# Rework of the projection schedule: late z groups made inside their own stage, q and k groups spread one per step, and new numbering, bank and wait helpers on all three engines

A Trainium2 kernel in raw Bass, reviewed for correctness before it was run.

## The reference

~~~python
import numpy as np
import jax
import jax.numpy as jnp
def _softmax(x, axis=-1):
    return jax.nn.softmax(x, axis=axis)
def _gelu(x):
    return jax.nn.gelu(x, approximate=True)
def _silu(x):
    return jax.nn.silu(x)
def _sigmoid(x):
    return jax.nn.sigmoid(x)
def _layernorm(x, axis=-1, eps=1e-05):
    m = jnp.mean(x, axis=axis, keepdims=True)
    v = jnp.var(x, axis=axis, keepdims=True)
    return (x - m) / jnp.sqrt(v + eps)
def _scatter_add(tgt, idx, src, axis=0):
    return tgt.at[idx].add(src)
def _segment_sum(src, seg, n):
    return jax.ops.segment_sum(src, seg, n)
kernel_name = 'mk_adj_seq_d1_adj_r2_2829be'
def setup_inputs(seed: int=0):
    np.random.seed(seed)
    _w = jnp.asarray
    def _rec_inputs():
        import jax
        import jax.numpy as jnp
        _gk = jax.random.key(seed)
        x = 7.22e-05 + 1 * jax.random.normal(jax.random.fold_in(_gk, 1), (8, 1024, 256), jnp.float32)
        _a = jax.random.bernoulli(jax.random.fold_in(_gk, 2), 0.00390625, (8, 1024, 1024))
        adj = _a.astype(jnp.int32)
        return (x, adj)
    x, adj = _rec_inputs()
    def _L0_gnn_setup():
        import jax, jax.numpy as jnp
        import numpy as np
        B, N, E, FF, L = (8, 1024, 256, 128, 2)
        LN_EPS = 1e-05
        SCALE = float(np.sqrt(FF))
        def layer_norm(x, g, b):
            m = jnp.mean(x, axis=-1, keepdims=True)
            v = jnp.mean(jnp.square(x - m), axis=-1, keepdims=True)
            return (x - m) * jax.lax.rsqrt(v + LN_EPS) * g + b
        key = jax.random.key(seed)
        ks = jax.random.split(key, 9)
        s = 0.02
        node_fts = jax.random.normal(ks[0], (B, N, E), jnp.float32)
        rel_edges = jax.random.randint(ks[1], (B, N, N), 0, 2, jnp.int32)
        Wq = jax.random.normal(ks[2], (L, FF, E), jnp.float32) * s
        bq = jnp.zeros((L, FF), jnp.float32)
        Wk = jax.random.normal(ks[3], (L, FF, E), jnp.float32) * s
        bk = jnp.zeros((L, FF), jnp.float32)
        Wc = jax.random.normal(ks[4], (L, E, E), jnp.float32) * s
        ln_g = jnp.ones((L, E), jnp.float32)
        ln_b = jnp.zeros((L, E), jnp.float32)
        return {'node_fts': node_fts, 'rel_edges': rel_edges, 'Wq': Wq, 'bq': bq, 'Wk': Wk, 'bk': bk, 'Wc': Wc, 'ln_g': ln_g, 'ln_b': ln_b}
    _L0_gnn_all = _L0_gnn_setup()
    _L0_gnn_in = {k: v for k, v in _L0_gnn_all.items() if k in ('Wq', 'bq', 'Wk', 'bk', 'Wc', 'ln_g', 'ln_b')}
    del _L0_gnn_all
    return {'x': x, 'adj': adj, 'L0_gnn_Wq': _L0_gnn_in['Wq'], 'L0_gnn_bq': _L0_gnn_in['bq'], 'L0_gnn_Wk': _L0_gnn_in['Wk'], 'L0_gnn_bk': _L0_gnn_in['bk'], 'L0_gnn_Wc': _L0_gnn_in['Wc'], 'L0_gnn_ln_g': _L0_gnn_in['ln_g'], 'L0_gnn_ln_b': _L0_gnn_in['ln_b']}
def reference(x, adj, L0_gnn_Wq, L0_gnn_bq, L0_gnn_Wk, L0_gnn_bk, L0_gnn_Wc, L0_gnn_ln_g, L0_gnn_ln_b):
    import jax
    import jax.numpy as jnp
    def _L0_gnn_ref(node_fts, rel_edges, Wq, bq, Wk, bk, Wc, ln_g, ln_b):
        import jax, jax.numpy as jnp
        import numpy as np
        B, N, E, FF, L = (8, 1024, 256, 128, 2)
        LN_EPS = 1e-05
        SCALE = float(np.sqrt(FF))
        def layer_norm(x, g, b):
            m = jnp.mean(x, axis=-1, keepdims=True)
            v = jnp.mean(jnp.square(x - m), axis=-1, keepdims=True)
            return (x - m) * jax.lax.rsqrt(v + LN_EPS) * g + b
        x = node_fts
        mask = rel_edges == 0
        for k in range(L):
            q = jnp.einsum('bnd,fd->bnf', x, Wq[k]) + bq[k]
            kk = jnp.einsum('bnd,fd->bnf', x, Wk[k]) + bk[k]
            scores = jnp.einsum('bof,bif->boi', q, kk) / SCALE
            scores = jnp.where(mask, -10000000000.0, scores)
            attn = jax.nn.softmax(scores, axis=2)
            attn = jnp.where(mask, 0.0, attn)
            ctx = jnp.einsum('boi,bid->bod', attn, x)
            ctx = jnp.einsum('bnd,ed->bne', ctx, Wc[k])
            x = layer_norm(x + ctx, ln_g[k], ln_b[k])
        return x
    x = _L0_gnn_ref(x, adj, L0_gnn_Wq, L0_gnn_bq, L0_gnn_Wk, L0_gnn_bk, L0_gnn_Wc, L0_gnn_ln_g, L0_gnn_ln_b)
    return x
_drawn_inputs = setup_inputs
def setup_inputs(seed=0):
    import zlib
    import numpy as np
    out = dict(_drawn_inputs(seed))
    spreads = {'L0_gnn_bq': (0.0, 0.8),
     'L0_gnn_bk': (0.0, 0.8),
     'L0_gnn_ln_g': (1.0, 0.2),
     'L0_gnn_ln_b': (0.0, 0.1)}
    factors = {'L0_gnn_Wq': 2.953, 'L0_gnn_Wk': 2.811}
    for name, (base, spread) in spreads.items():
        noise = np.random.default_rng([zlib.crc32(name.encode()), seed]).standard_normal(out[name].shape)
        drawn = base * np.exp(spread * noise) if base else spread * noise
        out[name] = jnp.asarray(drawn.astype(out[name].dtype))
    for name, factor in factors.items():
        out[name] = (out[name] * factor).astype(out[name].dtype)
    return out
~~~

## The kernel before

This version passed the check below.

~~~python
import concourse.bass as bass
from concourse import mybir
from contextlib import ExitStack
def gnn_kernel(nc, x, adj, wq, bq, wk, bk, wc, ln_g, ln_b, out):
    fp32 = mybir.dt.float32
    fp32r = mybir.dt.float32r
    bf16 = mybir.dt.bfloat16
    int32 = mybir.dt.int32
    ALU = mybir.AluOpType
    ACT = mybir.ActivationFunctionType
    P = 128
    NG, N, D = x.shape
    L, F, _ = wq.shape
    TILES = N // P
    DT = D // P
    PAIRS = NG // 2
    HALF = N // 2
    BANK = 512
    STAGES = 2 * L
    STEPS = STAGES * TILES
    EPS = 1e-5
    PENALTY = -1e30
    SCALE = float(F) ** 0.5
    NO_EDGE = -PENALTY / SCALE / 2
    SCHEDULE = [[("xT", 0)], [("xT", 1)], [("q", 0), ("k", 0)], [("xT", 2), ("z", 0)],
                [("z", 1)], [("xT", 3), ("z", 2)], [("q", 1), ("k", 1)], [("z", 3)]]
    ORDER = [group for step in SCHEDULE for group in step]
    GROUPS = len(ORDER)
    FIRST_ORDER = [("wqk", 0), ("xT", 0), ("xT", 1), ("xT", 2), ("xT", 3), ("wc", 0), ("q", 0), ("k", 0), ("k", 1),
                   ("q", 1), ("z", 0), ("z", 1), ("z", 2), ("z", 3), ("wqk", 1), ("wc", 1)]
    AHEAD = 10
    ADJ_RING = 4
    RING = 4
    x_v = x.rearrange("g (j a p) d -> g j p a d", p=P, a=2)
    out_v = out.rearrange("g (j a p) d -> g j p a d", p=P, a=2)
    adj_v = adj.rearrange("g (t p) i -> g t p i", p=P)
    ctx = ExitStack()
    with ctx:
        def sb(name, shape, dt=fp32):
            return ctx.enter_context(nc.sbuf_tensor(name, shape, dt))
        def pb(name, shape):
            return ctx.enter_context(nc.psum_tensor(name, shape, fp32))
        def sem(name):
            return ctx.enter_context(nc.semaphore(name))
        def split(name, shape):
            return sb(name + "_high", shape, fp32r), sb(name + "_low", shape, fp32r)
        ident = sb("ident", [P, P])
        wq_in = sb("wq_in", [P, L, D])
        wk_in = sb("wk_in", [P, L, D])
        wc_in = sb("wc_in", [P, L, DT, D])
        bq_sb = sb("bq_sb", [P, L])
        bk_sb = sb("bk_sb", [P, L])
        gain = sb("gain", [P, L, D])
        shift = sb("shift", [P, L, D])
        minus_half = sb("minus_half", [P, 1])
        eps = sb("eps", [P, 1])
        wqk = [split(f"wqk{k}", [P, 2, DT * F]) for k in range(L)]
        wcT = [split(f"wcT{k}", [P, DT, D]) for k in range(L)]
        nodes = [sb(f"nodes{s}", [P, TILES, D]) for s in range(2)]
        penalty = [sb(f"penalty{s}", [P, TILES, N], bf16) for s in range(2)]
        adj_in = sb("adj_in", [P, ADJ_RING, N], int32)
        xT = split("xT", [P, DT, N])
        q = [split(f"q{s}", [P, N]) for s in range(2)]
        k = [split(f"k{s}", [P, N]) for s in range(2)]
        z = [sb(f"z{s}", [P, TILES, 2, D], fp32r) for s in range(2)]
        probs = [sb(f"probs{s}", [P, N]) for s in range(2)]
        pT = [split(f"pT{s}", [P, TILES, P]) for s in range(2)]
        neg_max = sb("neg_max", [P, RING])
        row_sum = sb("row_sum", [P, RING])
        inverse = sb("inverse", [P, RING])
        weight = sb("weight", [P, RING])
        part = sb("part", [P, D])
        y = sb("y", [P, RING, D])
        stats = sb("stats", [P, RING, 6])
        moments = sb("moments", [P, RING, 2])
        var_eps = sb("var_eps", [P, 1])
        rstd = sb("rstd", [P, 1])
        normed = sb("normed", [P, D])
        centred = sb("centred", [P, D])
        scores_ps = pb("scores_ps", [P, N])
        pT_ps = pb("pT_ps", [P, N])
        ctx_ps = [pb(f"ctx_ps{s}", [P, BANK]) for s in range(2)]
        proj_ps = [pb(f"proj_ps{s}", [P, BANK]) for s in range(2)]
        wqk_arrived = sem("wqk_arrived")
        wc_arrived = sem("wc_arrived")
        biases_in = sem("biases_in")
        vectors_in = sem("vectors_in")
        constants = sem("constants")
        x_in = [[sem(f"x_in{s}{j}") for j in range(TILES // 2)] for s in range(2)]
        stored = [[sem(f"stored{s}{j}") for j in range(TILES // 2)] for s in range(2)]
        adj_arrived = [sem(f"adj_arrived{r}") for r in range(ADJ_RING)]
        penalties = sem("penalties")
        proj_made = sem("proj_made")
        proj_high = sem("proj_high")
        proj_split = sem("proj_split")
        scores_made = sem("scores_made")
        masked = sem("masked")
        probs_made = sem("probs_made")
        pT_made = sem("pT_made")
        pT_high = sem("pT_high")
        pT_split = sem("pT_split")
        ctx_made = sem("ctx_made")
        inverted = sem("inverted")
        weighted = sem("weighted")
        part_made = sem("part_made")
        y_made = sem("y_made")
        stats_made = sem("stats_made")
        moments_made = sem("moments_made")
        norm_step = sem("norm_step")
        nodes_made = sem("nodes_made")
        block = ctx.enter_context(nc.Block())
        def dest(group, s, part):
            kind, j = group
            if kind == "wqk":
                return wqk[j][part][:, :, :]
            if kind == "wc":
                return wcT[j][part][:, :, :]
            if kind == "xT":
                return xT[part][:, :, 2 * P * j:2 * P * (j + 1)]
            if kind == "z":
                return z[s % 2][:, 2 * j:2 * j + 2, part, :]
            return {"q": q, "k": k}[kind][s % 2][part][:, HALF * j:HALF * (j + 1)]
        def bank(s, n):
            return (proj_ps + ctx_ps)[n % 4] if s == 0 and n < AHEAD else proj_ps[n % 2]
        def bank_free(s, n):
            return n - 3 if s == 0 and n < AHEAD else n - 1
        def bank_as(s, n, group):
            ps = bank(s, n)[:, :]
            return ps.rearrange("p (a c) -> p a c", a=2) if group[0] not in ("q", "k") else ps
        def first_group(p, s):
            return p * (STAGES * GROUPS) + (len(FIRST_ORDER) + (s - 1) * GROUPS if s else 0)
        def place(s, group):
            return (FIRST_ORDER if s == 0 else ORDER).index(group)
        FIRST = range(TILES)
        BODY = range(TILES, STEPS + TILES)
        def exists(p, last, u):
            return u >= 0 and not (last and u >= STEPS)
        @block.sync
        def _(sp):
            def load_adj(graph, t, r):
                sp.dma_start(adj_in[:, r, :], adj_v[graph, t]).then_inc(adj_arrived[r], 16)
            def load_x(graph, s, j):
                sp.dma_start(nodes[s][:, 2 * j:2 * j + 2, :], x_v[graph, j]).then_inc(x_in[s][j], 16)
            def step(p, last, g):
                s, t = g // TILES, g % TILES
                for side in range(2):
                    j, odd = divmod(g - TILES * (2 + side) - 5, 2)
                    if odd == 0 and 0 <= j < TILES // 2:
                        sp.wait_ge(nodes_made, p * STEPS + (TILES * (2 + side) + 2 * j + 2))
                        sp.dma_start(out_v[p * 2 + side, j],
                                     nodes[side][:, 2 * j:2 * j + 2, :]).then_inc(stored[side][j], 16)
                    if odd == 1 and 0 <= j < TILES // 2 and not last:
                        sp.wait_ge(stored[side][j], p * 16 + 16)
                        load_x(p * 2 + (2 + side), side, j)
                if s == 4 and not last and t < ADJ_RING:
                    sp.wait_ge(penalties, p * 16 + (24 + t + 1))
                    load_adj(p * 2 + 3, ADJ_RING + t, t)
                if s == 1 and not last and t < ADJ_RING:
                    sp.wait_ge(penalties, p * 16 + (12 + t + 1))
                    load_adj(p * 2 + 2, t, t)
                if s == 3 and not last:
                    sp.wait_ge(penalties, p * 16 + (16 + t + 1))
                    load_adj(p * 2 + (2 if t < ADJ_RING else 3), (ADJ_RING + t) % TILES, t % ADJ_RING)
            for w_in, w in ((wq_in, wq), (wk_in, wk)):
                sp.dma_start(w_in[:, :, :], w.rearrange("l f d -> f l d")).then_inc(wqk_arrived, 16)
            for j in range(TILES // 2):
                load_x(0, 0, j)
            for layer in range(L):
                sp.dma_start(wc_in[:, layer], wc[layer].rearrange("(a p) d -> p a d", p=P)).then_inc(wc_arrived, 16)
            for t in range(ADJ_RING):
                load_adj(0, t, t)
            for j in range(TILES // 2):
                load_x(1, 1, j)
            for n in range(2 * TILES - ADJ_RING):
                sp.wait_ge(penalties, n + 1)
                load_adj((ADJ_RING + n) // TILES, (ADJ_RING + n) % TILES, n % ADJ_RING)
            for g in FIRST:
                step(0, False, g)
            with sp.Fori(0, PAIRS - 1) as p:
                for g in BODY:
                    step(p, False, g)
            for g in BODY:
                step(PAIRS - 1, True, g)
            for side in range(2):
                for j in range(TILES // 2):
                    sp.wait_ge(stored[side][j], 16 * PAIRS)
        @block.gpsimd
        def _(pool):
            nc.gpsimd.memset(ident[:, :], 0.0).then_inc(constants, 1)
            pool.wait_ge(constants, 1)
            nc.gpsimd.affine_select(out=ident[:, :], in_=ident[:, :], compare_op=ALU.not_equal, fill=1.0,
                                    base=0, pattern=[[-1, P]], channel_multiplier=1).then_inc(constants, 1)
            nc.gpsimd.memset(minus_half[:, :], -0.5).then_inc(constants, 1)
            nc.gpsimd.memset(eps[:, :], EPS).then_inc(constants, 1)
            with nc.allow_non_contiguous_dma(reason="a few bias values, once"):
                for b_sb, b in ((bq_sb, bq), (bk_sb, bk)):
                    pool.dma_start(b_sb[:, :], b.rearrange("l f -> f l")).then_inc(biases_in, 16)
            for v_sb, v in ((gain, ln_g), (shift, ln_b)):
                pool.dma_start(v_sb[:, :, :], v[None, :, :].to_broadcast([P, L, D])).then_inc(vectors_in, 16)
            pool.wait_ge(vectors_in, 32)
            pool.wait_ge(constants, 4)
            with pool.Fori(0, PAIRS) as p:
                for u in range(STEPS):
                    s, t = u // TILES, u % TILES
                    layer, r = s // 2, u % RING
                    done = p * (STEPS * 5) + 5 * u
                    pool.wait_ge(moments_made, p * STEPS + (u + 1))
                    nc.gpsimd.tensor_tensor(var_eps[:, :], moments[:, r, 1:2], eps[:, :],
                                            ALU.add).then_inc(norm_step, 1)
                    pool.wait_ge(norm_step, done + 1)
                    nc.gpsimd.tensor_tensor(rstd[:, :], var_eps[:, :], minus_half[:, :],
                                            ALU.pow).then_inc(norm_step, 1)
                    nc.gpsimd.tensor_tensor(centred[:, :], y[:, r, :], moments[:, r, 0:1].to_broadcast([P, D]),
                                            ALU.subtract).then_inc(norm_step, 1)
                    pool.wait_ge(norm_step, done + 3)
                    nc.gpsimd.tensor_tensor(normed[:, :], centred[:, :], rstd[:, :].to_broadcast([P, D]),
                                            ALU.mult).then_inc(norm_step, 1)
                    pool.wait_ge(norm_step, done + 4)
                    nc.gpsimd.tensor_tensor(centred[:, :], normed[:, :], gain[:, layer, :],
                                            ALU.mult).then_inc(norm_step, 1)
                    pool.wait_ge(norm_step, done + 5)
                    nc.gpsimd.tensor_tensor(nodes[s % 2][:, t, :], centred[:, :], shift[:, layer, :],
                                            ALU.add).then_inc(nodes_made, 1)
        @block.scalar
        def _(act):
            def proj_round(n, group, s, number):
                act.wait_ge(proj_made, number + 1)
                high = dest(group, s, 0)
                if group[0] in ("q", "k"):
                    bias = {"q": bq_sb, "k": bk_sb}[group[0]]
                    layer = s // 2 % L
                    nc.scalar.activation(high, bank_as(s, n, group), ACT.Identity,
                                         bias=bias[:, layer:layer + 1]).then_inc(proj_high, 1)
                else:
                    nc.scalar.activation(high, bank_as(s, n, group), ACT.Identity).then_inc(proj_high, 1)
            def projections(p, s, groups):
                for group in groups:
                    n = place(s, group)
                    proj_round(n, group, s, first_group(p, s) + n)
            def step(p, last, g):
                s, t = g // TILES, g % TILES
                u = g - 2
                if exists(p, last, u):
                    for h in range(2):
                        act.wait_ge(pT_made, p * (2 * STEPS) + (2 * u + h + 1))
                        nc.scalar.activation(pT[u % 2][0][:, 4 * h:4 * h + 4, :],
                                             pT_ps[:, BANK * h:BANK * (h + 1)].rearrange("p (a c) -> p a c", c=P),
                                             ACT.Identity).then_inc(pT_high, 1)
                if exists(p, last, g):
                    r = g % RING
                    act.wait_ge(masked, p * STEPS + (g + 1))
                    nc.scalar.activation(probs[g % 2][:, :], probs[g % 2][:, :], ACT.Exp,
                                         bias=neg_max[:, r:r + 1], scale=-1.0,
                                         accum_out=row_sum[:, r:r + 1]).then_inc(probs_made, 1)
                if g == 0:
                    projections(p, 0, FIRST_ORDER[AHEAD:])
                if exists(p, last, g + TILES):
                    projections(p, s + 1, SCHEDULE[t])
            act.wait_ge(biases_in, 32)
            projections(0, 0, FIRST_ORDER[:AHEAD])
            for g in FIRST:
                step(0, False, g)
            with act.Fori(0, PAIRS - 1) as p:
                for g in BODY:
                    step(p, False, g)
            for g in BODY:
                step(PAIRS - 1, True, g)
        @block.vector
        def _(dve):
            def proj_rest(n, group, s, number):
                dve.wait_ge(proj_high, number + 1)
                high, low = dest(group, s, 0).bitcast(fp32), dest(group, s, 1)
                if group[0] in ("q", "k"):
                    bias = {"q": bq_sb, "k": bk_sb}[group[0]]
                    layer = s // 2 % L
                    nc.vector.scalar_tensor_tensor(out=low, in0=bank_as(s, n, group), scalar=bias[:, layer:layer + 1],
                                                   in1=high, op0=ALU.add, op1=ALU.subtract).then_inc(proj_split, 1)
                else:
                    nc.vector.tensor_tensor(low, bank_as(s, n, group), high, ALU.subtract).then_inc(proj_split, 1)
            def projections(p, s, groups):
                for group in groups:
                    n = place(s, group)
                    proj_rest(n, group, s, first_group(p, s) + n)
            def make_penalty(p, n):
                r = n % ADJ_RING
                dve.wait_ge(adj_arrived[r], p * 64 + 16 * (n // ADJ_RING + 1))
                nc.vector.tensor_scalar(penalty[n // TILES % 2][:, n % TILES, :], adj_in[:, r, :], 0.0, PENALTY,
                                        ALU.is_equal, ALU.mult).then_inc(penalties, 1)
            def step(p, last, g):
                s, t = g // TILES, g % TILES
                u = g - 3
                if exists(p, last, u):
                    r = u % RING
                    dve.wait_ge(ctx_made, p * STEPS + (u + 1))
                    dve.wait_ge(weighted, p * STEPS + (u + 1))
                    if u >= RING:
                        dve.wait_ge(nodes_made, p * STEPS + (u - RING + 1))
                    nc.vector.scalar_tensor_tensor(out=part[:, :], in0=ctx_ps[u % 2][:, D:2 * D],
                                                   scalar=weight[:, r:r + 1],
                                                   in1=nodes[u // TILES % 2][:, u % TILES, :],
                                                   op0=ALU.mult, op1=ALU.add).then_inc(part_made, 1)
                v = g - 2
                if exists(p, last, v):
                    for h in range(2):
                        dve.wait_ge(pT_high, p * (2 * STEPS) + (2 * v + h + 1))
                        nc.vector.tensor_tensor(pT[v % 2][1][:, 4 * h:4 * h + 4, :],
                                                pT_ps[:, BANK * h:BANK * (h + 1)].rearrange("p (a c) -> p a c", c=P),
                                                pT[v % 2][0][:, 4 * h:4 * h + 4, :].bitcast(fp32),
                                                ALU.subtract).then_inc(pT_split, 1)
                if exists(p, last, u):
                    r = u % RING
                    dve.wait_ge(part_made, p * STEPS + (u + 1))
                    nc.vector.scalar_tensor_tensor(out=y[:, r, :], in0=ctx_ps[u % 2][:, 0:D],
                                                   scalar=weight[:, r:r + 1], in1=part[:, :],
                                                   op0=ALU.mult, op1=ALU.add).then_inc(y_made, 1)
                if exists(p, last, g):
                    if s == 0:
                        dve.wait_ge(penalties, t + 1)
                    elif t == 0 and s % STAGES < 2:
                        dve.wait_ge(penalties, p * 16 + (16 * (s // STAGES) + 8 * (s % STAGES + 1)))
                    dve.wait_ge(scores_made, p * STEPS + (g + 1))
                if exists(p, last, v):
                    r = v % RING
                    nc.vector.reciprocal(inverse[:, r:r + 1], row_sum[:, r:r + 1]).then_inc(inverted, 1)
                if exists(p, last, g):
                    r = g % RING
                    nc.vector.tensor_tensor_reduce(out=probs[g % 2][:, :], in0=scores_ps[:, :],
                                                   in1=penalty[s % 2][:, t, :], scale=-1.0 / SCALE, scalar=3e38,
                                                   op0=ALU.add, op1=ALU.min,
                                                   accum_out=neg_max[:, r:r + 1]).then_inc(masked, 1)
                if exists(p, last, v):
                    r = v % RING
                    dve.wait_ge(inverted, p * STEPS + (v + 1))
                    nc.vector.tensor_scalar(weight[:, r:r + 1], neg_max[:, r:r + 1], NO_EDGE,
                                            inverse[:, r:r + 1], ALU.is_lt, ALU.mult).then_inc(weighted, 1)
                if exists(p, last, u):
                    r = u % RING
                    dve.wait_ge(y_made, p * STEPS + (u + 1))
                    nc.vector.bn_stats(stats[:, r, :], y[:, r, :]).then_inc(stats_made, 1)
                if exists(p, last, u):
                    dve.wait_ge(stats_made, p * STEPS + (u + 1))
                if g == 0:
                    projections(p, 0, FIRST_ORDER[AHEAD:])
                if exists(p, last, g + TILES):
                    projections(p, s + 1, SCHEDULE[t])
                if exists(p, last, u):
                    r = u % RING
                    nc.vector.bn_aggr(moments[:, r, :], stats[:, r, :]).then_inc(moments_made, 1)
                if s == 0:
                    for n in range(2 + 2 * t, min(4 + 2 * t, 2 * TILES)):
                        make_penalty(p, n)
                if s in (3, 4) and not last:
                    make_penalty(p, 2 * TILES + TILES * (s - 3) + t)
            dve.wait_ge(biases_in, 32)
            projections(0, 0, FIRST_ORDER[:AHEAD])
            for t in range(2):
                make_penalty(0, t)
            for g in FIRST:
                step(0, False, g)
            with dve.Fori(0, PAIRS - 1) as p:
                for g in BODY:
                    step(p, False, g)
            for g in BODY:
                step(PAIRS - 1, True, g)
        @block.tensor
        def _(pe):
            def product(ps, terms):
                for i, (a, b) in enumerate(terms):
                    last = nc.tensor.matmul(ps, a, b, start=i == 0, stop=i == len(terms) - 1)
                return last
            def three(high_low_a, high_low_b):
                (ah, al), (bh, bl) = high_low_a, high_low_b
                return [(ah, bh), (ah, bl), (al, bh)]
            def projection(p, s, group):
                kind, j = group
                n = place(s, group)
                number = first_group(p, s) + n
                layer, side = s // 2 % L, s % 2
                if kind in ("wqk", "wc"):
                    if kind == "wqk":
                        pe.wait_ge(wqk_arrived, 32)
                    else:
                        pe.wait_ge(wc_arrived, 16 * L)
                    if bank_free(s, n) > 0:
                        pe.wait_ge(proj_split, bank_free(s, n))
                    for a in range(2):
                        for d in range(DT):
                            src = (wq_in, wk_in)[a][:, j, d * P:(d + 1) * P] if kind == "wqk" else \
                                wc_in[:, j, a, d * P:(d + 1) * P]
                            at = (a * DT + d) * P if kind == "wqk" else d * D + a * P
                            last = nc.tensor.transpose(bank(s, n)[:, at:at + P], src, ident[:, :])
                    last.then_inc(proj_made, 1)
                    return
                if kind == "xT":
                    if layer == 0:
                        pe.wait_ge(x_in[side][j], p * 16 + 16 * (s // STAGES + 1))
                    else:
                        pe.wait_ge(nodes_made, p * STEPS + (TILES * (s - 2) + 2 * j + 2))
                    if s > 0 or bank_free(s, n) > 0:
                        pe.wait_ge(proj_split, number - n + bank_free(s, n))
                    ps = bank_as(s, n, group)
                    for a in range(2):
                        for d in range(DT):
                            last = nc.tensor.transpose(ps[:, d, a * P:(a + 1) * P],
                                                       nodes[side][:, 2 * j + a, d * P:(d + 1) * P], ident[:, :])
                    last.then_inc(proj_made, 1)
                    return
                needs = place(s, ("xT", j if kind == "z" else 2 * j + 1))
                needs = max(needs, place(s, ("wqk" if kind != "z" else "wc", 0)) if s == 0 else 0)
                pe.wait_ge(proj_split, number - n + max(bank_free(s, n), needs + 1))
                if kind == "z":
                    w = wcT[layer]
                    for a in range(2):
                        c = (2 * j + a) * P
                        last = product(bank(s, n)[:, a * D:(a + 1) * D],
                                       [pair for d in range(DT)
                                        for pair in three([xT[part][:, d, c:c + P] for part in range(2)],
                                                          [w[part][:, d, :] for part in range(2)])])
                else:
                    w, m = wqk[layer], 0 if kind == "q" else 1
                    last = product(bank(s, n)[:, :],
                                   [pair for d in range(DT)
                                    for pair in three([w[part][:, m, d * F:(d + 1) * F] for part in range(2)],
                                                      [xT[part][:, d, HALF * j:HALF * (j + 1)]
                                                       for part in range(2)])])
                last.then_inc(proj_made, 1)
            def step(p, last, g):
                s, t = g // TILES, g % TILES
                side = s % 2
                if exists(p, last, g):
                    if t == 0:
                        pe.wait_ge(proj_split, first_group(p, s) + (max(place(s, ("k", 1)), place(s, ("q", 1))) + 1))
                    if g > 0:
                        pe.wait_ge(masked, p * STEPS + g)
                    rows = slice(t * P, (t + 1) * P)
                    (qh, ql), (kh, kl) = q[side], k[side]
                    halves = [(scores_ps[:, HALF * h:HALF * (h + 1)], slice(HALF * h, HALF * (h + 1)))
                              for h in range(2)]
                    for ps, cols in halves:
                        nc.tensor.matmul(ps, qh[:, rows], kh[:, cols], start=True, stop=False)
                        nc.tensor.matmul(ps, qh[:, rows], kl[:, cols], start=False, stop=False)
                    for ps, cols in halves:
                        done = nc.tensor.matmul(ps, ql[:, rows], kh[:, cols], start=False, stop=True)
                    done.then_inc(scores_made, 1)
                if g == 0:
                    for group in FIRST_ORDER[AHEAD:]:
                        projection(p, 0, group)
                if exists(p, last, g + TILES):
                    for group in SCHEDULE[t]:
                        projection(p, s + 1, group)
                v = g - 1
                if exists(p, last, v):
                    pe.wait_ge(probs_made, p * STEPS + (v + 1))
                    for i in range(TILES):
                        if i % 4 == 0 and v > 0:
                            pe.wait_ge(pT_split, p * (2 * STEPS) + (2 * (v - 1) + i // 4 + 1))
                        done = nc.tensor.transpose(pT_ps[:, i * P:(i + 1) * P],
                                                   probs[v % 2][:, i * P:(i + 1) * P], ident[:, :])
                        if i % 4 == 3:
                            done.then_inc(pT_made, 1)
                u = g - 2
                if exists(p, last, u):
                    if u % TILES == 0:
                        pe.wait_ge(proj_split, first_group(p, u // TILES) + (place(u // TILES, ("z", 3)) + 1))
                    zz, ps = z[u // TILES % 2], ctx_ps[u % 2]
                    pe.wait_ge(pT_split, p * (2 * STEPS) + (2 * u + 2))
                    (high, low) = pT[u % 2]
                    for i in range(TILES):
                        nc.tensor.matmul(ps[:, :], high[:, i, :], zz[:, i, :, :].rearrange("p a d -> p (a d)"),
                                         start=i == 0, stop=False)
                        done = nc.tensor.matmul(ps[:, 0:D], low[:, i, :], zz[:, i, 0, :],
                                                start=False, stop=i == TILES - 1)
                    done.then_inc(ctx_made, 1)
            pe.wait_ge(constants, 2)
            for group in FIRST_ORDER[:AHEAD]:
                projection(0, 0, group)
            for g in FIRST:
                step(0, False, g)
            with pe.Fori(0, PAIRS - 1) as p:
                for g in BODY:
                    step(p, False, g)
            for g in BODY:
                step(PAIRS - 1, True, g)
_INS = ['x', 'adj', 'L0_gnn_Wq', 'L0_gnn_bq', 'L0_gnn_Wk', 'L0_gnn_bk', 'L0_gnn_Wc', 'L0_gnn_ln_g', 'L0_gnn_ln_b']
def kernel(**inputs):
    import numpy as _np
    import concourse.bacc as _bacc
    from concourse import mybir as _mybir
    from concourse.bass_utils import run_bass_kernel_spmd as _run
    nc = _bacc.Bacc("TRN2", target_bir_lowering=False, num_devices=1)
    arrays, args = {}, []
    for name in _INS:
        a = _np.ascontiguousarray(inputs[name])
        arrays[f"in_{name}"] = a
        args.append(nc.dram_tensor(f"in_{name}", a.shape, _mybir.dt.from_np(a.dtype), kind="ExternalInput").ap())
    args.append(nc.dram_tensor("out_0", inputs["x"].shape, _mybir.dt.float32, kind="ExternalOutput").ap())
    gnn_kernel(nc, *args)
    r = _run(nc, [arrays], core_ids=[0])
    return r.results[0]["out_0"]
~~~

## The change

The change spreads the projection work more evenly over the eight steps of a stage. The last two z groups are made in the first two steps of the stage that uses them, and q and k groups no longer share a step. One list, `groups_of`, now gives tensor, scalar and vector engines the same groups with a single running number per group. From that number the code derives the PSUM bank, the point at which the bank is free, and the `proj_split` count that says an operand is ready.

~~~diff
--- before.py
+++ after.py
@@ -21,15 +21,16 @@
     EPS = 1e-5
     PENALTY = -1e30
     SCALE = float(F) ** 0.5
     NO_EDGE = -PENALTY / SCALE / 2
-    SCHEDULE = [[("xT", 0)], [("xT", 1)], [("q", 0), ("k", 0)], [("xT", 2), ("z", 0)],
-                [("z", 1)], [("xT", 3), ("z", 2)], [("q", 1), ("k", 1)], [("z", 3)]]
-    ORDER = [group for step in SCHEDULE for group in step]
-    GROUPS = len(ORDER)
-    FIRST_ORDER = [("wqk", 0), ("xT", 0), ("xT", 1), ("xT", 2), ("xT", 3), ("wc", 0), ("q", 0), ("k", 0), ("k", 1),
-                   ("q", 1), ("z", 0), ("z", 1), ("z", 2), ("z", 3), ("wqk", 1), ("wc", 1)]
-    AHEAD = 10
+    SCHEDULE = [[("z", 2, 0), ("xT", 0, 1)], [("z", 3, 0), ("xT", 1, 1)], [("q", 0, 1)],
+                [("k", 0, 1), ("xT", 2, 1)], [("z", 0, 1)], [("z", 1, 1), ("xT", 3, 1)], [("q", 1, 1)],
+                [("k", 1, 1)]]
+    AHEAD = [("wqk", 0), ("xT", 0), ("xT", 1), ("xT", 2), ("xT", 3), ("wc", 0), ("q", 0), ("k", 0), ("k", 1),
+             ("q", 1)]
+    BEHIND = [("z", 0), ("z", 1), ("wqk", 1), ("wc", 1)]
+    FIRST_GROUPS = len(AHEAD + BEHIND)
+    GROUPS = sum(map(len, SCHEDULE))
     ADJ_RING = 4
     RING = 4
     x_v = x.rearrange("g (j a p) d -> g j p a d", p=P, a=2)
     out_v = out.rearrange("g (j a p) d -> g j p a d", p=P, a=2)
@@ -108,10 +109,9 @@
         moments_made = sem("moments_made")
         norm_step = sem("norm_step")
         nodes_made = sem("nodes_made")
         block = ctx.enter_context(nc.Block())
-        def dest(group, s, part):
-            kind, j = group
+        def dest(kind, j, s, part):
             if kind == "wqk":
                 return wqk[j][part][:, :, :]
             if kind == "wc":
                 return wcT[j][part][:, :, :]
@@ -119,19 +119,31 @@
                 return xT[part][:, :, 2 * P * j:2 * P * (j + 1)]
             if kind == "z":
                 return z[s % 2][:, 2 * j:2 * j + 2, part, :]
             return {"q": q, "k": k}[kind][s % 2][part][:, HALF * j:HALF * (j + 1)]
-        def bank(s, n):
-            return (proj_ps + ctx_ps)[n % 4] if s == 0 and n < AHEAD else proj_ps[n % 2]
-        def bank_free(s, n):
-            return n - 3 if s == 0 and n < AHEAD else n - 1
-        def bank_as(s, n, group):
-            ps = bank(s, n)[:, :]
-            return ps.rearrange("p (a c) -> p a c", a=2) if group[0] not in ("q", "k") else ps
-        def first_group(p, s):
-            return p * (STAGES * GROUPS) + (len(FIRST_ORDER) + (s - 1) * GROUPS if s else 0)
-        def place(s, group):
-            return (FIRST_ORDER if s == 0 else ORDER).index(group)
+        def bank(n):
+            return (proj_ps + ctx_ps)[n % 4] if n < len(AHEAD) else proj_ps[n % 2]
+        def bank_free(n):
+            return n - 3 if n < len(AHEAD) else n - 1
+        def bank_as(n, kind):
+            ps = bank(n)[:, :]
+            return ps if kind in ("q", "k") else ps.rearrange("p (a c) -> p a c", a=2)
+        PAIR_GROUPS = STAGES * GROUPS
+        def stage_groups(last, s):
+            return [(kind, j, s + on) for step in SCHEDULE for kind, j, on in step
+                    if not (last and s + on >= STAGES)]
+        def groups_of(last, g):
+            s, t = g // TILES, g % TILES
+            made = stage_groups(last, s)
+            first = [(kind, j, 0, len(AHEAD) + i) for i, (kind, j) in enumerate(BEHIND)] if g == 0 else []
+            return first + [(kind, j, s + on, FIRST_GROUPS + s * GROUPS + made.index((kind, j, s + on)))
+                            for kind, j, on in SCHEDULE[t] if (kind, j, s + on) in made]
+        AHEAD_GROUPS = [(kind, j, 0, i) for i, (kind, j) in enumerate(AHEAD)]
+        def split_with(last, kind, j, s):
+            if s == 0 and (kind, j) in AHEAD + BEHIND:
+                return (AHEAD + BEHIND).index((kind, j)) + 1
+            made_in = s if (kind, j, 0) in [group for step in SCHEDULE for group in step] else s - 1
+            return FIRST_GROUPS + made_in * GROUPS + stage_groups(last, made_in).index((kind, j, s)) + 1
         FIRST = range(TILES)
         BODY = range(TILES, STEPS + TILES)
         def exists(p, last, u):
             return u >= 0 and not (last and u >= STEPS)
@@ -222,22 +234,16 @@
                     nc.gpsimd.tensor_tensor(nodes[s % 2][:, t, :], centred[:, :], shift[:, layer, :],
                                             ALU.add).then_inc(nodes_made, 1)
         @block.scalar
         def _(act):
-            def proj_round(n, group, s, number):
-                act.wait_ge(proj_made, number + 1)
-                high = dest(group, s, 0)
-                if group[0] in ("q", "k"):
-                    bias = {"q": bq_sb, "k": bk_sb}[group[0]]
+            def projections(p, groups):
+                for kind, j, s, n in groups:
+                    act.wait_ge(proj_made, p * PAIR_GROUPS + (n + 1))
+                    bias = {"q": bq_sb, "k": bk_sb}.get(kind)
                     layer = s // 2 % L
-                    nc.scalar.activation(high, bank_as(s, n, group), ACT.Identity,
-                                         bias=bias[:, layer:layer + 1]).then_inc(proj_high, 1)
-                else:
-                    nc.scalar.activation(high, bank_as(s, n, group), ACT.Identity).then_inc(proj_high, 1)
-            def projections(p, s, groups):
-                for group in groups:
-                    n = place(s, group)
-                    proj_round(n, group, s, first_group(p, s) + n)
+                    nc.scalar.activation(dest(kind, j, s, 0), bank_as(n, kind), ACT.Identity,
+                                         bias=0.0 if bias is None else bias[:, layer:layer + 1],
+                                         ).then_inc(proj_high, 1)
             def step(p, last, g):
                 s, t = g // TILES, g % TILES
                 u = g - 2
                 if exists(p, last, u):
@@ -251,14 +257,11 @@
                     act.wait_ge(masked, p * STEPS + (g + 1))
                     nc.scalar.activation(probs[g % 2][:, :], probs[g % 2][:, :], ACT.Exp,
                                          bias=neg_max[:, r:r + 1], scale=-1.0,
                                          accum_out=row_sum[:, r:r + 1]).then_inc(probs_made, 1)
-                if g == 0:
-                    projections(p, 0, FIRST_ORDER[AHEAD:])
-                if exists(p, last, g + TILES):
-                    projections(p, s + 1, SCHEDULE[t])
+                projections(p, groups_of(last, g))
             act.wait_ge(biases_in, 32)
-            projections(0, 0, FIRST_ORDER[:AHEAD])
+            projections(0, AHEAD_GROUPS)
             for g in FIRST:
                 step(0, False, g)
             with act.Fori(0, PAIRS - 1) as p:
                 for g in BODY:
@@ -266,22 +269,18 @@
             for g in BODY:
                 step(PAIRS - 1, True, g)
         @block.vector
         def _(dve):
-            def proj_rest(n, group, s, number):
-                dve.wait_ge(proj_high, number + 1)
-                high, low = dest(group, s, 0).bitcast(fp32), dest(group, s, 1)
-                if group[0] in ("q", "k"):
-                    bias = {"q": bq_sb, "k": bk_sb}[group[0]]
-                    layer = s // 2 % L
-                    nc.vector.scalar_tensor_tensor(out=low, in0=bank_as(s, n, group), scalar=bias[:, layer:layer + 1],
-                                                   in1=high, op0=ALU.add, op1=ALU.subtract).then_inc(proj_split, 1)
-                else:
-                    nc.vector.tensor_tensor(low, bank_as(s, n, group), high, ALU.subtract).then_inc(proj_split, 1)
-            def projections(p, s, groups):
-                for group in groups:
-                    n = place(s, group)
-                    proj_rest(n, group, s, first_group(p, s) + n)
+            def projections(p, groups):
+                for kind, j, s, n in groups:
+                    dve.wait_ge(proj_high, p * PAIR_GROUPS + (n + 1))
+                    high, low = dest(kind, j, s, 0).bitcast(fp32), dest(kind, j, s, 1)
+                    if kind in ("q", "k"):
+                        bias, layer = {"q": bq_sb, "k": bk_sb}[kind], s // 2 % L
+                        nc.vector.scalar_tensor_tensor(out=low, in0=bank_as(n, kind), scalar=bias[:, layer:layer + 1],
+                                                       in1=high, op0=ALU.add, op1=ALU.subtract).then_inc(proj_split, 1)
+                    else:
+                        nc.vector.tensor_tensor(low, bank_as(n, kind), high, ALU.subtract).then_inc(proj_split, 1)
             def make_penalty(p, n):
                 r = n % ADJ_RING
                 dve.wait_ge(adj_arrived[r], p * 64 + 16 * (n // ADJ_RING + 1))
                 nc.vector.tensor_scalar(penalty[n // TILES % 2][:, n % TILES, :], adj_in[:, r, :], 0.0, PENALTY,
@@ -338,12 +337,9 @@
                     dve.wait_ge(y_made, p * STEPS + (u + 1))
                     nc.vector.bn_stats(stats[:, r, :], y[:, r, :]).then_inc(stats_made, 1)
                 if exists(p, last, u):
                     dve.wait_ge(stats_made, p * STEPS + (u + 1))
-                if g == 0:
-                    projections(p, 0, FIRST_ORDER[AHEAD:])
-                if exists(p, last, g + TILES):
-                    projections(p, s + 1, SCHEDULE[t])
+                projections(p, groups_of(last, g))
                 if exists(p, last, u):
                     r = u % RING
                     nc.vector.bn_aggr(moments[:, r, :], stats[:, r, :]).then_inc(moments_made, 1)
                 if s == 0:
@@ -351,9 +347,9 @@
                         make_penalty(p, n)
                 if s in (3, 4) and not last:
                     make_penalty(p, 2 * TILES + TILES * (s - 3) + t)
             dve.wait_ge(biases_in, 32)
-            projections(0, 0, FIRST_ORDER[:AHEAD])
+            projections(0, AHEAD_GROUPS)
             for t in range(2):
                 make_penalty(0, t)
             for g in FIRST:
                 step(0, False, g)
@@ -370,67 +366,61 @@
                 return last
             def three(high_low_a, high_low_b):
                 (ah, al), (bh, bl) = high_low_a, high_low_b
                 return [(ah, bh), (ah, bl), (al, bh)]
-            def projection(p, s, group):
-                kind, j = group
-                n = place(s, group)
-                number = first_group(p, s) + n
+            def projection(p, last, kind, j, s, n):
                 layer, side = s // 2 % L, s % 2
+                free = bank_free(n)
+                if kind in ("q", "k"):
+                    free = max(free, split_with(last, "xT", 2 * j + 1, s))
+                if kind == "z":
+                    free = max(free, split_with(last, "xT", j, s))
+                if s == 0 and kind in ("q", "z"):
+                    free = max(free, split_with(last, "wqk" if kind == "q" else "wc", 0, 0))
+                if free > 0:
+                    pe.wait_ge(proj_split, p * PAIR_GROUPS + free)
                 if kind in ("wqk", "wc"):
                     if kind == "wqk":
                         pe.wait_ge(wqk_arrived, 32)
                     else:
                         pe.wait_ge(wc_arrived, 16 * L)
-                    if bank_free(s, n) > 0:
-                        pe.wait_ge(proj_split, bank_free(s, n))
                     for a in range(2):
                         for d in range(DT):
                             src = (wq_in, wk_in)[a][:, j, d * P:(d + 1) * P] if kind == "wqk" else \
                                 wc_in[:, j, a, d * P:(d + 1) * P]
                             at = (a * DT + d) * P if kind == "wqk" else d * D + a * P
-                            last = nc.tensor.transpose(bank(s, n)[:, at:at + P], src, ident[:, :])
-                    last.then_inc(proj_made, 1)
-                    return
-                if kind == "xT":
+                            done = nc.tensor.transpose(bank(n)[:, at:at + P], src, ident[:, :])
+                elif kind == "xT":
                     if layer == 0:
                         pe.wait_ge(x_in[side][j], p * 16 + 16 * (s // STAGES + 1))
                     else:
                         pe.wait_ge(nodes_made, p * STEPS + (TILES * (s - 2) + 2 * j + 2))
-                    if s > 0 or bank_free(s, n) > 0:
-                        pe.wait_ge(proj_split, number - n + bank_free(s, n))
-                    ps = bank_as(s, n, group)
                     for a in range(2):
                         for d in range(DT):
-                            last = nc.tensor.transpose(ps[:, d, a * P:(a + 1) * P],
+                            done = nc.tensor.transpose(bank_as(n, kind)[:, d, a * P:(a + 1) * P],
                                                        nodes[side][:, 2 * j + a, d * P:(d + 1) * P], ident[:, :])
-                    last.then_inc(proj_made, 1)
-                    return
-                needs = place(s, ("xT", j if kind == "z" else 2 * j + 1))
-                needs = max(needs, place(s, ("wqk" if kind != "z" else "wc", 0)) if s == 0 else 0)
-                pe.wait_ge(proj_split, number - n + max(bank_free(s, n), needs + 1))
-                if kind == "z":
-                    w = wcT[layer]
+                elif kind == "z":
+                    high_low_w = wcT[layer]
                     for a in range(2):
                         c = (2 * j + a) * P
-                        last = product(bank(s, n)[:, a * D:(a + 1) * D],
+                        done = product(bank(n)[:, a * D:(a + 1) * D],
                                        [pair for d in range(DT)
-                                        for pair in three([xT[part][:, d, c:c + P] for part in range(2)],
-                                                          [w[part][:, d, :] for part in range(2)])])
+                                        for pair in three([part[:, d, c:c + P] for part in xT],
+                                                          [part[:, d, :] for part in high_low_w])])
                 else:
-                    w, m = wqk[layer], 0 if kind == "q" else 1
-                    last = product(bank(s, n)[:, :],
+                    m = 0 if kind == "q" else 1
+                    done = product(bank(n)[:, :],
                                    [pair for d in range(DT)
-                                    for pair in three([w[part][:, m, d * F:(d + 1) * F] for part in range(2)],
-                                                      [xT[part][:, d, HALF * j:HALF * (j + 1)]
-                                                       for part in range(2)])])
-                last.then_inc(proj_made, 1)
+                                    for pair in three([part[:, m, d * F:(d + 1) * F] for part in wqk[layer]],
+                                                      [part[:, d, HALF * j:HALF * (j + 1)] for part in xT])])
+                done.then_inc(proj_made, 1)
             def step(p, last, g):
                 s, t = g // TILES, g % TILES
                 side = s % 2
                 if exists(p, last, g):
                     if t == 0:
-                        pe.wait_ge(proj_split, first_group(p, s) + (max(place(s, ("k", 1)), place(s, ("q", 1))) + 1))
+                        pe.wait_ge(proj_split, p * PAIR_GROUPS + max(split_with(last, kind, 1, s)
+                                                                     for kind in ("q", "k")))
                     if g > 0:
                         pe.wait_ge(masked, p * STEPS + g)
                     rows = slice(t * P, (t + 1) * P)
                     (qh, ql), (kh, kl) = q[side], k[side]
@@ -441,14 +431,10 @@
                         nc.tensor.matmul(ps, qh[:, rows], kl[:, cols], start=False, stop=False)
                     for ps, cols in halves:
                         done = nc.tensor.matmul(ps, ql[:, rows], kh[:, cols], start=False, stop=True)
                     done.then_inc(scores_made, 1)
-                if g == 0:
-                    for group in FIRST_ORDER[AHEAD:]:
-                        projection(p, 0, group)
-                if exists(p, last, g + TILES):
-                    for group in SCHEDULE[t]:
-                        projection(p, s + 1, group)
+                for group in groups_of(last, g):
+                    projection(p, last, *group)
                 v = g - 1
                 if exists(p, last, v):
                     pe.wait_ge(probs_made, p * STEPS + (v + 1))
                     for i in range(TILES):
@@ -460,9 +446,9 @@
                             done.then_inc(pT_made, 1)
                 u = g - 2
                 if exists(p, last, u):
                     if u % TILES == 0:
-                        pe.wait_ge(proj_split, first_group(p, u // TILES) + (place(u // TILES, ("z", 3)) + 1))
+                        pe.wait_ge(proj_split, p * PAIR_GROUPS + split_with(last, "z", 3, u // TILES))
                     zz, ps = z[u // TILES % 2], ctx_ps[u % 2]
                     pe.wait_ge(pT_split, p * (2 * STEPS) + (2 * u + 2))
                     (high, low) = pT[u % 2]
                     for i in range(TILES):
@@ -471,10 +457,10 @@
                         done = nc.tensor.matmul(ps[:, 0:D], low[:, i, :], zz[:, i, 0, :],
                                                 start=False, stop=i == TILES - 1)
                     done.then_inc(ctx_made, 1)
             pe.wait_ge(constants, 2)
-            for group in FIRST_ORDER[:AHEAD]:
-                projection(0, 0, group)
+            for group in AHEAD_GROUPS:
+                projection(0, False, *group)
             for g in FIRST:
                 step(0, False, g)
             with pe.Fori(0, PAIRS - 1) as p:
                 for g in BODY:
~~~

## The check

The check is the build for the chip, then a run in the instruction-level simulator with its race detector on. The run must end, and the outputs must be finite and agree with the reference within bounds. The ways it can end:

A. it passes
B. a data race: two accesses to the same memory (SBUF, PSUM or DRAM) that nothing orders, a PSUM bank conflict among them
C. a semaphore race: a wait that different increments can meet, or an increment or clear that is not ordered with a wait and can change what the wait sees
D. deadlock or hang: instructions wait on each other for ever, whether the build finds the cycle, the simulator stops, or the run times out
E. NaN or inf turns up in an output or on the way
F. wrong values: finite, but they differ from the reference by more than the check allows
G. a read of memory that was never written or still holds another tile's data, or an access out of bounds
H. the build refuses the kernel: no space, an operand or instruction that the hardware rules do not allow, or a check of the builder such as low-precision accumulation
I. the chip stops the program with an error

## The review, before the run

**Numbering.** This deserves the least trust, because three engines count by it.
- `AHEAD` has 10 groups (0 to 9) and `BEHIND` has 4 (10 to 13). Each stage adds 12: `FIRST_GROUPS + s * GROUPS + made.index(...)`.
- The prologue issues 14 + 12 = 26 groups. A loop trip covers stages 1 to 4, numbers 26 to 73, which is 48. The next trip starts at 48 + 26 = 74, so there is no gap.
- In the last pair, `not (last and s + on >= STAGES)` leaves stage 3 with only z2 and z3, numbers 50 and 51, and stage 4 with none. The ctx wait for stage 3 asks for `p * 48 + 52`, which is exactly the final total.
- `split_with` uses the same filtered list. For example, z3 of stage 0 is number 16 and its wait is 17; k1 of stage 1 is number 25 and its wait is 26.
- All three engines walk `groups_of(last, g)` in the same order.

**Projection banks.**
- For n of 10 or more, the bank is `proj_ps[n % 2]` and the wait is n − 1 splits, so group n − 2 has been read by both ACT and DVE.
- 48 is even, so parity holds across trips.
- At the seam, n = 10 takes the bank of n = 8 after 9 splits, and n = 11 takes that of n = 9 after 10.
- The ctx banks lent to groups 6 and 7 are free before the first ctx, which waits for 17 splits.

**The single `xT` buffer.**
- z2 of stage s reads columns 512:768 at t = 0. xT0 of stage s+1 then writes 0:256.
- z3 reads 768:1024 at t = 1. xT1 writes 256:512, xT2 overwrites z2's columns only at t = 3, and xT3 overwrites z3's only at t = 5.
- ACT writes after `proj_made` from transposes that follow those matmuls in PE order, and DVE writes after `proj_high`.
- q0 waits for xT1 split, q1 for xT3, and z j for xT j.

**`z`, `q`, `k`.**
- All are doubled by stage parity. z0 of stage s+1 is written at t = 4 into the slot that stage s−1's ctx last reads at t = 1 of stage s.
- z2 and z3 of stage s land in the slot of stage s−2, long finished. ctx for stage s begins at t = 2, after `split_with(last, "z", 3, ...)`; z0 to z2 carry lower numbers.
- Scores at t = 0 wait for both q1 and k1.

**Weights.** Only q and z of stage 0 wait for layer 0 weights. Each k follows q0 on PE, so that wait already covers it. Layer 1 weights are groups 12 and 13, well below every later wait.

**Deadlock.**
- Outside step 0, every split wait among PE's groups of step G concerns groups of step G−1 or earlier. q0 and q1 need the immediately preceding group.
- DVE's projections of step G−1 need scores and projections of PE step G−1, and pT and ctx only from step G−2. That closes no cycle.
- At g = 0 the six groups pipeline two deep, and PE has already issued scores(0).
- xT groups keep their old steps (0, 1, 3, 5). xT0 needs `nodes_made` for tile G−7 and the others for G−6, so those waits are met as before.

**Loads and penalties.** The sync queue, gpsimd and penalty code are unchanged, and no count there depends on the moved groups.

**Shapes and operands.**
- `bank_as` gives the same views. `dest` has the same slices with split arguments.
- `part` inside comprehensions is local and does not disturb the SBUF tensor `part`.
- The explicit `bias=0.0` on Identity is a small builder question. The skill page "ScalarE: Activation LUTs" allows an immediate bias, and earlier calls omitted it.
- No use of `place`, `first_group` or `FIRST_ORDER` remains.

**Numerics.** The products, their order inside a group and the start flags are unchanged. The two `start` products of a z group use disjoint columns, one after the other, which the skill page "PSUM — Partial Sum Buffer" permits because the first is complete.

Chances: A 93%, B 2%, C 0.5%, D 2%, E 0.3%, F 1%, G 0.4%, H 0.6%, I 0.2%.

Forecast: A

## The result

The version passed the check.

## Why

**One number per group.** Tensor, scalar and vector all walk `groups_of(last, g)`. For each group, tensor raises `proj_made` once, scalar raises `proj_high` once and vector raises `proj_split` once. `AHEAD` holds 0 to 9, `BEHIND` 10 to 13, and stage 0 holds 14 to 25. A loop trip covers stages 1 to 4, numbers 26 to 73. The next trip starts at 48 + 26 = 74, so `p * PAIR_GROUPS` leaves neither a gap nor an overlap.

**The shortened tail.** In the last pair, stage 3 keeps only z2 and z3, because `stage_groups` drops entries `if not (last and s + on >= STAGES)`. They become 50 and 51, and the ctx wait for stage 3 asks for `p * 48 + 52`. With p = 3 that is 196, the final total. Had the filter stood only in `groups_of` and not in the list that `made.index` searches, z3 would be 52. Scalar would then wait for `proj_made` at 53 above the pair's base while tensor stops at 52, and nothing would raise it again (not run).

**Two kinds of lookup.** A late z is made in its own stage, the rest one stage earlier. `made_in` separates the two, so z3 of stage 1 is number 28 with its wait at 29, and k1 of stage 1 is number 25 with its wait at 26. Looking z3 up in stage s − 1 would find no such triple, and `index` would raise an error while the kernel is built (not run).

**`xT` has one copy.** z2 and z3 of stage s now run while `xT` is being refilled for stage s + 1. At t = 0, z2 reads columns 512:768 and the new xT0 goes to 0:256. At t = 1, z3 reads 768:1024 and xT1 goes to 256:512. Columns 512:768 are overwritten only by the group at t = 3, and 768:1024 only at t = 5. Scalar writes them after `act.wait_ge(proj_made, p * PAIR_GROUPS + (n + 1))`, a count raised by tensor work that follows the z products in program order. In stage 0, putting `("xT", 2, 1)` ahead of `("z", 2, 0)` would let the new columns replace the old under the z2 product (not run).

**`z` before use.** z3 is projected at t = 1, and ctx begins at t = 2 after `split_with(last, "z", 3, u // TILES)`. Moving z3 to t = 2 would not hang (not run): in that step tensor's projections still come before ctx, so the later split of z3 would only delay it. At t = 3 it would hang (not run), since the ctx wait at t = 2 stands earlier in tensor's code than the projection it needs.

**Banks.** From n = 10 on, group n uses `proj_ps[n % 2]` and waits for n − 1 splits. Vector's split of n − 2 follows scalar's read, so both readers are done. The borrowed ctx banks are last used by groups 6 and 7, and the first ctx waits for 17 splits.

**No cycle.** Tensor's split waits in a step, outside the first, concern groups of the step before or earlier. Scores at t = 0 need k1, now projected in the step just before, at t = 7. Of tensor's work, vector needs nothing later than the step-7 scores and projections to reach that split.

The pass shows that the kernel builds, ends, is free of detected races and agrees with the reference. It gives no timing, so it does not show that the new schedule is faster, and none of the slips above was tried.

## On a chip

No run on a chip is shown, so speed there is open, and so is the real rounding of the high and low parts. The single increment on each group's last matmul rests on matmuls completing in program order, which the Trainium skill's page "TensorE: Matmul & The Clock Gate" states as measured. The ordering of readers and writers on each projection bank rests on the code's semaphores, not on simulator timing.

## The review in hindsight

The forecast of a pass was right. The deciding step was to count the numbers through the seams: 25 to 26 after the prologue, 73 to 74 between trips, and 50 and 51 in the shortened last pair, ending on the exact total the last ctx wait asks for. The second was to set the columns read by the late z2 and z3 beside the columns refilled in each step of the next stage, since `xT` is not doubled.

Two points were thinner than the rest. The deadlock argument lists what vector's step needs but leaves out `dve.wait_ge(nodes_made, p * STEPS + (u - RING + 1))`. That wait is unchanged and concerns a tile four behind u, so it closes no cycle, but it belonged in the list. The parity remark says that 48 is even; more simply, four stages per pair make the trip's count a multiple of four whatever `GROUPS` is. Neither affects the conclusion.

## What to carry to other kernels

When a schedule moves work across a stage boundary, recount the shared group number at every seam: prologue to loop, trip to trip, and the shortened last trip. Derive issue, bank and wait from the same filtered list on every engine. For an operand buffer with a single copy, set the columns still being read beside the columns being refilled, step by step. For each moved producer, check that it stands in its engine's code before the first wait on it by that same engine.
